# A change to a kernel

A Trainium2 kernel in raw Bass. Each change is traced through the code before it is run; then its result is given, and at the end why.

## The inputs

From the reference program:

~~~python
kernel_name = 'mk_gps_d1_gnn_r32_7830a0'
~~~

The reference program's inputs, by name, type and shape:

~~~text
x: float32 [3125, 256]
src: int32 [53125]
dst: int32 [53125]
edge_type_64: int32 [53125]
L0_gnn_query_emb: float32 [256]
L0_gnn_Wq: float32 [256, 256]
L0_gnn_bq: float32 [256]
L0_gnn_Wk: float32 [256, 256]
L0_gnn_bk: float32 [256]
L0_gnn_Wv: float32 [256, 256]
L0_gnn_bv: float32 [256]
L0_gnn_rel_w: float32 [64, 64]
L0_gnn_Wo: float32 [256, 256]
L0_gnn_bo: float32 [256]
L0_gnn_gamma: float32 [256]
L0_gnn_beta: float32 [256]
L0_mix_Wq: float32 [256, 256]
L0_mix_Wkv: float32 [512, 256]
L0_mix_Wproj: float32 [256, 256]
L0_mix_bproj: float32 [256]
L0_ffn_gate_w: float32 [256, 8]
L0_ffn_gate_b: float32 [8]
L0_ffn_W1: float32 [8, 256, 512]
L0_ffn_b1: float32 [8, 512]
L0_ffn_W2: float32 [8, 512, 256]
L0_ffn_b2: float32 [8, 256]
~~~

## The kernel

This version passes the check below. Parts that the changes do not touch are left out, as marked.

~~~python
from contextlib import ExitStack
import concourse.bass as bass
from concourse import mybir
F32 = mybir.dt.float32
BF16 = mybir.dt.bfloat16
I32 = mybir.dt.int32
ALU = mybir.AluOpType
ACT = mybir.ActivationFunctionType
AX = mybir.AxisListType
P = 128
N = 3125
C = 256
NT = (N + P - 1) // P
# ... lines 14 to 16 left out
H, D = 4, 64
NREL = 64
MD = 32
NS = ET + NT - 1
SC = 2
SP_ = NS // SC
G = 4
CP = 8
NCH = NS // CP
# ... lines 26 to 31 stand in the diff
KVW = C + A
EW = CB_ + 2
BIG = 1.0e30
EPS = 1.0e-5
NEXP, HID = 8, 512
LAST = N - (NT - 1) * P
HC = HID // P
# ... lines 39 to 42 left out
NSLOT = NTILE * SLOTS
PADDST = 4095
assert NTILE % UE == 0 and N % P != 0
assert SC * SP_ == NS and NCH * CP == NS and G == 4 and CB_ * H <= P
class Seq:
    def __init__(self, eng, sem, base=0, per=None):
        self.eng, self.sem, self.base, self.n, self.per = eng, sem, base, 0, per
    def __call__(self, ins):
        ins.then_inc(self.sem, 1)
        self.n += 1
        self.eng.wait_ge(self.sem, self.base + self.n)
    def close(self):
        assert self.per is None or self.n == self.per, (self.n, self.per)
def wait(eng, sem, count):
    if isinstance(count, int) and count <= 0:
        return
    eng.wait_ge(sem, count)
def each_tile(eng, body):
    for i in range(NT):
        body(i, i % 2)
def load_values(nc, engine, ap, high):
    return nc.values_load_multi_w_load_instructions(ap, engines=(engine,), min_val=0, max_val=high,
                                                    skip_runtime_bounds_check_because="the step list holds node blocks only")[1]
def phase_project(nc, sem, T, d):
# ... lines 67 to 79 left out
    X, W, WQM, rstd, nmr = T["X"], T["W"], T["WQM"], T["rstd"], T["nmr"]
# ... lines 81 to 90 left out
    def by_head(t):
        return t.rearrange("p (h d) -> p h d", h=H)
    with nc.Block() as block:
        @block.sync
        def _(sp):
# ... lines 96 to 102 left out
            for j, n in enumerate(("g_Wq", "g_Wk", "g_Wv")):
                sp.dma_start(W[:, :, j * C:(j + 1) * C], d[n].rearrange("(k p) n -> p k n", p=P)).then_inc(s_wg, 16)
            sp.dma_start(W[:, :, 3 * C:5 * C], d["m_WkvT"].rearrange("(k p) n -> p k n", p=P)).then_inc(s_wm, 16)
            sp.dma_start(WQM[:, :, :], d["m_WqT"].rearrange("(k p) n -> p k n", p=P)).then_inc(s_wm, 16)
            for j, n in enumerate(("g_bq", "g_bk", "g_bv")):
                sp.dma_start(T["bias"][:, j * C:(j + 1) * C], d[n].rearrange("(a n) -> a n", a=1).broadcast_to([P, C])).then_inc(s_b, 16)
            for h in range(2):
                sp.dma_start(T["rel"][h * NREL:(h + 1) * NREL, :], d["g_rel_w"]).then_inc(s_b, 16)
            for j, n in enumerate(("g_bo", "m_bproj", "g_beta")):
                sp.dma_start(T["rb"][:, j, :], d[n].rearrange("(a n) -> a n", a=1).broadcast_to([P, C])).then_inc(s_bb, 16)
# ... lines 113 to 125 left out
            for i in range(NT):
                h = i % 2
                sp.wait_ge(s_kvb, 2 * i + 2)
                sp.dma_start(d["kv"][i * P:(i + 1) * P, :], kvb[:, h, :]).then_inc(s_out[h], 16)
# ... lines 130 to 145 left out
        def _(pool):
# ... lines 147 to 152 left out
            for c in range(SC):
                pool.indirect_dma_start(EI[0:SP_, c, :], None, d["edges"], bass.IndirectOffsetOnAxis(ap=T["tI"][0:SP_, c:c + 1], axis=0)).then_inc(s_eg, 16)
            pool.memset(T["ACC"][:, :], 0.0).then_inc(s_id, 1)
# ... lines 156 to 180 left out
        def _(v):
# ... lines 182 to 189 left out
            v.tensor_scalar(T["ident"][:, :], T["iota_f"][:, :], T["iota_p"][:, 0:1], None, ALU.is_equal).then_inc(s_one, 1)
# ... lines 191 to 230 left out
            def normalise(i):
                wait(v, s_t, i - 2)
                wait(v, s_xb, 2 * (i - 2))
                v.tensor_scalar(xnb[:, i % 3, :], X[:, i, :], rstd[:, i:i + 1],
                                nmr[:, i:i + 1], ALU.mult, ALU.add).then_inc(s_xn, 1)
            def step_list():
# ... lines 237 to 241 left out
                v.tensor_tensor(T["bS"][:, :], T["s_f"][:, :], T["cnt"][:, :], ALU.subtract).then_inc(s_bs, 1)
# ... lines 243 to 245 left out
            def block_rows():
                v.wait_ge(s_sp, 2)
                blocks = spread[0:1, :].rearrange("a (c p) -> a c p", c=SC)
                q(v.tensor_scalar(T["qRow"][0:1, :].rearrange("a (p c) -> a c p", c=SC), blocks, float(3 * C), None, ALU.mult))
                q(v.tensor_scalar(T["aRow"][0:1, :].rearrange("a (p c) -> a c p", c=SC), blocks, float(A), None, ALU.mult))
# ... lines 251 to 267 left out
                    q(v.tensor_copy(T["rel3"][:, n, :], T["rel"][:, :]))
# ... lines 269 to 278 left out
            def ends(n, pen, end):
                q(v.tensor_copy(el[:, 2 + n, :], pen[:, :, end]))
                q(v.tensor_copy(PEN[:, :, n, :], pen))
                q(v.memset(PEN[:, :, n, end:end + 1], -BIG))
                q(v.memset(pen[:, :, end:end + 1], 0.0))
# ... lines 284 to 321 left out
            def evacuate(i, h):
                v.wait_ge(s_mm, i + 1)
                wait(v, s_q3, i - 1)
                v.scalar_tensor_tensor(out=qf[:, h, :], in0=ps_n[:, h, 0, 0:C], scalar=0.125,
                                       in1=T["bias"][:, 0:C], op0=ALU.mult, op1=ALU.add).then_inc(s_qf, 1)
# ... lines 327 to 336 left out
                v.tensor_scalar(kb[:, h, :], kb[:, h, :], T["mask"][:, i:i + 1], None, ALU.mult).then_inc(s_k, 1)
# ... lines 338 to 361 left out
        def _(a):
# ... lines 363 to 366 left out
            def copy_turned(i, h):
# ... lines 368 to 371 left out
                a.copy(xnT[:, h, :, :], turned[:, :, :]).then_inc(s_tc, 1)
            def parts(i, h):
# ... lines 374 to 379 left out
                a.copy(vb[:, h, :, 0:P], ps_n[:, h, 2, 0:C].rearrange("p (a c) -> p a c", a=2)).then_inc(s_vb, 1)
# ... lines 381 to 397 left out
        def _(pe):
            def turn(i, h):
# ... lines 400 to 403 left out
                pe.transpose(turned[:, 1, :], xnb[:, i % 3, P:C], T["ident"][:, :]).then_inc(s_t, 1)
# ... lines 405 to 430 left out
            def turn_steps(k, i):
# ... lines 432 to 437 left out
                pe.transpose(side[:, R:2 * R], DL[0:R, c, j * P:(j + 1) * P], T["ident"][0:R, 0:R]).then_inc(s_pe, 1)
# ... lines 439 to 443 left out
            for i in range(NT):
# ... lines 445 to 449 left out
                if i == 0:
                    pe.wait_ge(s_bs, 1)
                    pe.wait_ge(s_tiles, 1)
                    for c in range(SC):
                        m = pe.transpose(spread[0:1, c * SP_:(c + 1) * SP_], T["bS"][0:SP_, c:c + 1], T["ident"][0:SP_, 0:SP_])
# ... lines 455 to 462 left out
def phase_edges(nc, sem, T, d):
    s_g = [sem(f"ed_gathered{n}") for n in range(GS)]
    s_bc = [sem(f"ed_rows{h}") for h in range(2)]
    s_bt = [sem(f"ed_type_rows{h}") for h in range(2)]
    s_bl = [sem(f"ed_breaks{h}") for h in range(2)]
    (s_ix, s_oh, s_u, s_qe, s_ku, s_mu, s_sc, s_pm, s_wv, s_pw, s_o, s_acc, s_rs, s_ld, s_wd, s_ot) = (sem("ed_" + n) for n in
        ("indices", "onehots", "relations", "queries", "modified", "multiplied", "scores", "placements", "weighted", "placed", "products",
         "added", "rescaled", "loads", "weighted_by_vector", "type_onehots"))
    (s_t1, s_t2, s_t3, s_t4, s_ez, s_sm, s_ex, s_lr, s_w) = (sem("sm_" + n) for n in
# ... lines 472 to 484 stand in the diff
        @block.sync
        def _(sp):
            def rows(G_):
                h = G_ % 2
                wait(sp, s_oh, G_ - 1)
                s0 = G_ * G // 2
                sp.dma_start(T["dlb"][:, h, :], d["dl_rows"][s0:s0 + G // 2, :].rearrange("s e -> (s e)").unsqueeze(0).broadcast_to([P, G * P])).then_inc(s_bc[h], 16)
                if h == 0:
                    m = G_ // 2
                    wait(sp, s_ot, m - 1)
                    for j in range(2):
                        s1 = s0 + j * G // 2
                        sp.dma_start(T["tyb"][j * NREL:(j + 1) * NREL, m % 2, :],
                                     d["ty_rows"][s1:s1 + G // 2, :].rearrange("s e -> (s e)").unsqueeze(0).broadcast_to([NREL, G * P])).then_inc(s_bt[m % 2], 16)
            def breaks(c, g):
                wait(sp, s_sm, (c - 1) * SMV)
                sp.dma_start(T["BR"][g::H, c % 2, :, :], d["brk"][c * CB_:(c + 1) * CB_, :].rearrange("r (t e) -> r t e", t=4)).then_inc(s_bl[c % 2], 16)
                sp.dma_start(T["ET"][0:1, c % 2, g, :, 1:CB_ + 1],
                             d["links"][g:g + 1, c * CB_:(c + 1) * CB_].unsqueeze(1).broadcast_to([1, H, CB_])).then_inc(s_bl[c % 2], 16)
            rows(0)
            rows(1)
            sp.dma_start(T["d0"][:, :], d["dl0"][::SP_ // NCH, :].rearrange("n a -> a n").broadcast_to([H, NCH]), allow_slow_non_contiguous=True).then_inc(s_ld, 16)
            for c in range(NCH):
                for g in range(CG):
                    if c * CG + g + 2 < NG:
                        rows(c * CG + g + 2)
                    breaks(c, g)
        @block.gpsimd
        def _(pool):
            for c in range(NCH):
                pool.wait_ge(s_ix, c + 1)
# ... lines 516 to 524 stand in the diff
        def _(a):
            def indices(c):
                if c >= KR:
                    last = (c - KR) * CG + CG - 1
                    a.wait_ge(s_g[last % GS], 16 * G * (last // GS + 1))
                a.copy(T["ixs"][:, c % KR, :], T["SRC"][:, c * CB_:(c + 1) * CB_]).then_inc(s_ix, 1)
            def weigh(p):
                c, x = divmod(p, CP)
                for s in (2 * x, 2 * x + 1):
                    for h in range(H):
                        part = kv[:, c % KR, s, C + h * (D + 1):C + (h + 1) * (D + 1)]
                        m = a.activation(part, part, ACT.Copy, scale=W[:, c % 2, s * H + h:s * H + h + 1])
                m.then_inc(s_wv, 1)
            def blocks(p):
# ... lines 539 to 549 stand in the diff
                wait(a, s_lr, c)
# ... lines 551 to 560 stand in the diff
            for i in range(NCH + 2):
# ... lines 562 to 586 stand in the diff
                h = G_ % 2
                half = slice(h * NREL, (h + 1) * NREL)
                pe.wait_ge(s_ot, G_ // 2 + 1)
                wait(pe, s_ku, G_ - 1)
                for k in range(G):
                    for n in range(3):
                        m = pe.matmul(T["ps_u"][:, h, k * D:(k + 1) * D], T["OT"][half, G_ // 2 % 2, k * P:(k + 1) * P], T["rel3"][half, n, :],
                                      start=(n == 0), stop=(n == 2))
                m.then_inc(s_u, 1)
            def queries(p, at):
                h = p // 2 % 2
                pe.wait_ge(s_oh, p // 2 + 1)
                wait(pe, s_mu, p - 2)
                for k in range(2):
                    for n in range(3):
                        m = pe.matmul(T["ps_qe"][:, p % 3, k, :], T["PT"][:, h, (p % 2 * 2 + k) * P:(p % 2 * 2 + k + 1) * P],
                                      T["Q3"][:, bass.ds(at + n * C, C)], start=(n == 0), stop=(n == 2))
                m.then_inc(s_qe, 1)
            def rows(G_):
                return load_values(nc, mybir.EngineType.PE, T["qRow"][0:1, 2 * G_:2 * G_ + 2], (NT - 1) * 3 * C)
            def blocks(p):
                return load_values(nc, mybir.EngineType.PE, T["aRow"][0:1, p:p + 2], (NT - 1) * A)
            def aggregate(p):
                c, x = divmod(p, CP)
                pe.wait_ge(s_pm, p // 2 + 1)
                if on_vector(p):
# ... lines 613 to 643 stand in the diff
            queries(1, at[1])
            for i in range(NCH + 2):
# ... lines 646 to 675 stand in the diff
                wait(v, s_qe, 2 * (G_ - 1))
                v.tensor_scalar(T["PT"][:, h, :], T["dlb"][:, h, :], T["iota_p"][:, 0:1], None, ALU.is_equal).then_inc(s_oh, 1)
                if h == 0:
                    m = G_ // 2
                    v.wait_ge(s_bt[m % 2], 32 * (m // 2 + 1))
                    v.tensor_scalar(T["OT"][:, m % 2, :], T["tyb"][:, m % 2, :], T["iota_t"][:, 0:1], None, ALU.is_equal).then_inc(s_ot, 1)
            def keys(G_):
                c, g = divmod(G_, CG)
                return kv[:, c % KR, g * G:(g + 1) * G, 0:C]
            def modify(G_):
                v.wait_ge(s_g[G_ % GS], 16 * G * (G_ // GS + 1))
                v.wait_ge(s_u, G_ + 1)
                k = keys(G_).rearrange("p s (h d) -> p s h d", h=H)
                v.tensor_tensor(k, k, T["ps_u"][:, G_ % 2, 0:G * D].rearrange("p (s d) -> p s d", s=G).unsqueeze(2).broadcast_to([P, G, H, D]),
                                ALU.add).then_inc(s_ku, 1)
            def multiply(p):
                v.wait_ge(s_ku, p // 2 + 1)
                v.wait_ge(s_qe, p + 1)
                k = keys(p // 2)[:, p % 2 * 2:p % 2 * 2 + 2, :]
                v.tensor_tensor(k, k, T["ps_qe"][:, p % 3, :, :], ALU.mult).then_inc(s_mu, 1)
            def reduce(G_):
                c, g = divmod(G_, CG)
                v.wait_ge(s_mu, 2 * G_ + 2)
                wait(v, s_t1, c - 1)
                v.tensor_reduce(S[:, c % 2, g * G * H:(g + 1) * G * H].rearrange("p (s h) -> p s h", h=H),
                                keys(G_).rearrange("p s (h d) -> p s h d", h=H), AX.X, ALU.add).then_inc(s_sc, 1)
            def place(p):
                wait(v, s_pw, p - 2)
                v.tensor_tensor(PM[:, p // 2 % 2, :, :], T["iota_f"][:, :].unsqueeze(1).broadcast_to([P, G, P]),
                                T["DC"][:, 2 * p:2 * p + G].unsqueeze(2).broadcast_to([P, G, P]), ALU.is_equal).then_inc(s_pm, 1)
            def weigh(p):
                c, x = divmod(p, CP)
                v.wait_ge(s_w, 2 * c + 2)
                part = kv[:, c % KR, 2 * x:2 * x + 2, C:KVW].rearrange("p s (h d) -> p s h d", h=H)
# ... lines 710 to 721 stand in the diff
            def line(t):
                return t.rearrange("a h s -> a (h s)")
            def turned_line(t):
                return t.rearrange("a (s h) -> a h s", h=H)
            def run_forward(c):
# ... lines 727 to 733 stand in the diff
                wait(v, s_t2, c)
                v.tensor_tensor_scan(SB[:, ::-1], br[:, 1, ::-1], SF[:, ::-1], -BIG, ALU.add, ALU.max).then_inc(s_sm, 1)
            def carry(c):
                br, et = chunk_rows(c)
                v.wait_ge(s_ez, c + 1)
                v.tensor_tensor_scan(line(ec[0:1, 0, :, :]), line(et[:, 0, :, :]), line(ez[0:1, 0, :, :]), -BIG, ALU.add, ALU.max).then_inc(s_sm, 1)
                v.tensor_tensor_scan(line(ec[0:1, 1, :, :])[:, ::-1], line(et[:, 1, :, :])[:, ::-1], line(ez[0:1, 1, :, :])[:, ::-1], -BIG,
                                     ALU.add, ALU.max).then_inc(s_sm, 1)
            def carried(c):
                br, et = chunk_rows(c)
                v.wait_ge(s_sm, c * SMV + 4)
                wait(v, s_t3, c)
                v.tensor_copy(ez[0:1, 0, :, 0:1], ec[0:1, 0, :, CB_:CB_ + 1]).then_inc(s_sm, 1)
                v.tensor_tensor(turned_line(cr[0:1, 0, :]), ec[0:1, 0, :, 0:CB_], et[:, 2, :, 1:CB_ + 1], ALU.add).then_inc(s_sm, 1)
                v.tensor_tensor(turned_line(cr[0:1, 1, :]), ec[0:1, 1, :, 2:EW], et[:, 3, :, 1:CB_ + 1], ALU.add).then_inc(s_sm, 1)
            def carry_in(c, n):
                br, et = chunk_rows(c)
                if n == 0:
                    v.wait_ge(s_t3, c + 1)
# ... lines 753 to 766 stand in the diff
                wait(v, s_t4, c)
                v.wait_ge(s_ex, c + 1)
                v.scalar_tensor_tensor(out=T["LR"][:, :], in0=T["OH"][:, :], scalar=T["SE"][0:H, P:P + 1], in1=T["OH"][:, :],
                                       op0=ALU.mult, op1=ALU.subtract).then_inc(s_lr, 1)
            onehots(0)
            for i in range(NCH + 2):
                for g in range(CG):
                    G_ = i * CG + g
                    p = (i - 2) * CP + 2 * g
                    c = i - 1
                    scored, softmax, summed = G_ < NG, 1 <= i <= NCH, i >= 2
                    if G_ + 1 < NG:
                        onehots(G_ + 1)
                    if softmax and g == 3:
# ... lines 781 to 814 stand in the diff
         "empty_nodes", "empty_added", "messages", "mix_scaled"))
    s_am, s_t, s_tc, s_pr, s_q, s_sq1, s_a1, s_rc1, s_yn, s_yg, s_res, s_sq2, s_a2, s_rc2, s_xf, s_xt, s_gt, s_gc, s_gp, s_e = (sem("cb_" + n) for n in
        ("mix_products", "turned", "turned_copied", "products", "residual_added", "variance", "deviation", "inverse_deviation", "normed",
         "scaled", "residuals", "second_variance", "second_deviation", "second_inverse_deviation", "second_normed", "rows_stored",
         "gate_turned", "gate_copied", "gate_products", "gate_exponents"))
    CT_ = 5
    NC_ = NT // CT_
    INV, ST2, AG2, INV2, GL = 2, 4, 5, 6, 7
    s_vt, s_xr = ([sem(f"cb_{n}{c}") for c in range(NC_)] for n in ("v_rows", "q_and_residual_rows"))
    X, QT, ACC, Y, VB = (T[n] for n in ("X", "QT", "ACC", "Y", "VB"))
    ps_a, ps_t2, ps_y, ps_g, mT, gT, AT, MB = (T[n] for n in ("ps_a2", "ps_t2", "ps_y", "ps_g", "mT", "gT", "AT", "MB"))
    acc3 = ACC[:, :].rearrange("p (t a) -> p t a", a=A)
# ... lines 827 to 831 left out
    def by_head(t):
        return t.rearrange("p t (h d) -> p t h d", h=H)
    def spread(t, c, n):
        return chunk(t, c).unsqueeze(3).broadcast_to([P, CT_, H, n])
    with nc.Block() as block:
        @block.sync
        def _(sp):
            def nodes(c):
                n0, n1 = c * CT_ * P, (c + 1) * CT_ * P
                sp.dma_start(chunk(VB, c), d["kv"][n0:n1, C:KVW].rearrange("(t p) c -> p t c", p=P)).then_inc(s_vt[c], 16)
# ... lines 842 to 847 left out
            sp.dma_start(T["gamma"][:, :], d["g_gamma"].rearrange("(a n) -> a n", a=1).broadcast_to([P, C])).then_inc(s_gw, 16)
            nodes(1)
            sp.dma_start(T["GW"][:, :, :], d["f_gate_w"].rearrange("(k p) n -> p k n", p=P)).then_inc(s_gw, 16)
            sp.dma_start(T["gb"][:, :], d["f_gate_b"].rearrange("(a n) -> a n", a=1).broadcast_to([P, NEXP])).then_inc(s_gw, 16)
            for c in range(2, NC_):
                nodes(c)
            for c in range(NC_):
                sp.wait_ge(s_res, (c + 1) * CT_)
                sp.dma_start(d["acc"][c * CT_ * P:(c + 1) * CT_ * P, :].rearrange("(t p) c -> p t c", p=P), chunk(X, c)).then_inc(s_xt, 16)
# ... lines 857 to 860 left out
        def _(pool):
# ... lines 862 to 865 left out
            def empty_nodes(c):
                pool.wait_ge(s_vt[c], 16)
                pool.tensor_tensor(by_head(chunk(VB, c)), by_head(chunk(VB, c)), spread(T["iz"], c, D + 1), ALU.mult).then_inc(s_pv, 1)
                pool.wait_ge(s_pv, 2 * c - 1)
                pool.tensor_tensor(chunk(acc3, c), chunk(acc3, c), chunk(VB, c), ALU.add).then_inc(s_pv, 1)
            def scale(t):
                pool.wait_ge(s_yn, t + 1)
                pool.tensor_tensor(Y[:, t, :], Y[:, t, :], T["gamma"][:, :], ALU.mult).then_inc(s_yg, 1)
# ... lines 874 to 886 left out
        def _(v):
# ... lines 888 to 899 left out
            for a in range(2):
                v.tensor_tensor(MB[:, a, 4 - 4 * a:4 - 4 * a + P], T["CTX"][:, a, 0:P], T["BD"][:, :], ALU.mult).then_inc(s_cb, 1)
                v.tensor_scalar(MB[:, a, a * P:a * P + 4], T["BD"][:, ::MD], T["CTX"][:, a, P:P + 1], None, ALU.mult).then_inc(s_cb, 1)
# ... lines 903 to 910 left out
            at = {}
# ... lines 912 to 915 left out
            def noted(*key):
                v.wait_ge(s_v, at[key])
# ... lines 918 to 922 left out
            def message(t):
                wait(v, s_pv, 2 * (t // CT_))
                v.tensor_tensor(VB[:, t, 0:C].rearrange("p (h d) -> p h d", h=H), acc3[:, t, :].rearrange("p (h d) -> p h d", h=H)[:, :, 0:D],
                                dn[:, t, :].unsqueeze(2).broadcast_to([P, H, D]), ALU.mult).then_inc(s_ms, 1)
# ... lines 927 to 930 left out
            def scale_mix(i):
                noted("rd", i)
                wait(v, s_t, i - 1)
                v.scalar_tensor_tensor(out=AT[:, i % 2, :].rearrange("p (h d) -> p h d", d=MD), in0=T["rd"][:, i % 2, :].unsqueeze(2).broadcast_to([P, MH, MD]),
                                       scalar=1.0e6, in1=ps_a[:, i % 2, 4:4 + C].rearrange("p (h d) -> p h d", d=MD), op0=ALU.min, op1=ALU.mult).then_inc(s_as, 1)
# ... lines 936 to 948 left out
            def offset(t, norm, signal):
                noted("rs", norm, t)
                v.scalar_tensor_tensor(out=T["nm2"][:, norm, t:t + 1], in0=T["mv2"][:, norm, t, 0:1], scalar=-1.0, in1=T["rs2"][:, norm, t:t + 1],
                                       op0=ALU.mult, op1=ALU.mult).then_inc(signal, 1)
# ... lines 953 to 989 left out
            v.tensor_tensor(LG[:, :, :], LG[:, :, :], b3(mx), ALU.subtract).then_inc(s_e, 1)
# ... lines 991 to 1004 left out
        def _(a):
            def turned(i):
                a.wait_ge(s_t, i + 1)
                wait(a, s_pr, i - 1)
                a.copy(mT[:, i % 2, :, :], ps_t2[:, i % 2, :].rearrange("p (k n) -> p k n", k=4)).then_inc(s_tc, 1)
            def gate_turned(j):
                a.wait_ge(s_gt, j + 1)
                wait(a, s_gp, j - 1)
                a.copy(gT[:, j % 2, :, :], ps_g[:, 0:C].rearrange("p (k n) -> p k n", k=2)).then_inc(s_gc, 1)
# ... lines 1014 to 1093 left out
def phase_route(nc, sem, T, d):
    s_i, s_c, s_v, s_m, s_pe, s_ohh, s_ohl, s_oa, s_ow, s_mm, s_w = (sem("rt_" + n) for n in
# ... lines 1096 to 1106 left out
    with nc.Block() as block:
        @block.sync
        def _(sp):
            for e in range(NEXP):
                w1 = T["W1"][:, e * W1C:(e + 1) * W1C]
                sp.dma_start(w1[:, 0:2 * HID].rearrange("p (k n) -> p k n", k=2), d["f_W1"][e].rearrange("(k p) n -> p k n", p=P)).then_inc(s_w, 16)
                sp.dma_start(w1[:, 2 * HID:W1C], d["f_b1"][e].rearrange("(k p) -> p k", p=P), allow_slow_non_contiguous=True).then_inc(s_w, 16)
                sp.dma_start(T["W2"][:, e * HC * C:(e + 1) * HC * C].rearrange("p (k n) -> p k n", k=HC),
                             d["f_W2"][e].rearrange("(k p) n -> p k n", p=P)).then_inc(s_w, 16)
                sp.dma_start(T["B2"][:, e * C:(e + 1) * C], d["f_b2"][e:e + 1, :].broadcast_to([P, C])).then_inc(s_w, 16)
            sp.wait_ge(s_w, 64 * NEXP)
        @block.gpsimd
        def _(pool):
# ... lines 1120 to 1124 left out
            for k in range(NBLK):
                pool.wait_ge(s_ohh, k + 1)
                pool.tensor_tensor(OX[:, k * BA:(k + 1) * BA, 0, :], OH[:, k * BA:(k + 1) * BA, :],
                                   part(T["asg"], k).unsqueeze(2).broadcast_to([P, BA, NB]), ALU.mult).then_inc(s_oa, 1)
        @block.scalar
        def _(a):
            a.wait_ge(s_i, 4)
            a.copy(T["asg"][:, :], T["as_i"][:, :]).then_inc(s_c, 1)
            a.copy(T["slot"][:, :], T["sl_i"][:, :]).then_inc(s_c, 1)
            a.copy(T["tl"][:, :], T["tl_i"][:, :]).then_inc(s_c, 1)
            a.copy(T["c4"][0:1, :], T["c4_i"][0:1, :]).then_inc(s_c, 1)
# ... lines 1136 to 1141 left out
        def _(v):
# ... lines 1143 to 1166 left out
            def tile_onehots(k):
                v.tensor_tensor(OH[:, k * BA:(k + 1) * BA, :], T["iota_f"][:, 0:NB].unsqueeze(1).broadcast_to([P, BA, NB]),
                                part(T["hi_f"], k).unsqueeze(2).broadcast_to([P, BA, NB]), ALU.is_equal).then_inc(s_ohh, 1)
            def row_onehots(k):
                v.tensor_tensor(OL[:, k * BA:(k + 1) * BA, :], T["iota_f"][:, :].unsqueeze(1).broadcast_to([P, BA, P]),
                                part(T["lo_f"], k).unsqueeze(2).broadcast_to([P, BA, P]), ALU.is_equal).then_inc(s_ohl, 1)
# ... lines 1173 to 1191 left out
            v.scalar_tensor_tensor(out=t1, in0=vv, scalar=0.0, in1=T["slot"][:, :], op0=ALU.is_equal, op1=ALU.mult).then_inc(s_v, 1)
# ... lines 1193 to 1211 left out
def phase_experts(nc, sem, T, d):
# ... lines 1213 to 1231 left out
    with nc.Block() as block:
        @block.sync
        def _(sp):
# ... lines 1235 to 1237 left out
            sp.dma_start(d["out"][0:whole, :].rearrange("(a b) c -> a (b c)", b=13), d["acc"][0:whole, :].rearrange("(a b) c -> a (b c)", b=13)).then_inc(s_out, 16)
            sp.dma_start(d["out"][whole:N, :], d["acc"][whole:N, :]).then_inc(s_out, 16)
            sp.wait_ge(s_out, 32)
        @block.gpsimd
        def _(pool):
            turns = []
            def gather(j, u):
                pool.wait_ge(s_gi, UE * j + u + 1)
                pool.nop(nofuse=True)
                for w in range(HB):
                    pool.indirect_dma_start(XG[:, (u * HB + w) * C:(u * HB + w + 1) * C], None, d["xtab"],
                                            bass.IndirectOffsetOnAxis(ap=T["GX"][:, u, w:w + 1], axis=0)).then_inc(s_gx[u], 16)
# ... lines 1250 to 1271 left out
        def _(a):
            def gather_indices(j, u):
                g = UE * j + u
                wait(a, s_t, g - UE + 1)
                a.copy(T["GX"][:, u, :], T["GI"][:, bass.ds(g * HB, HB)]).then_inc(s_gi, 1)
            def weights(j, u):
                g = UE * j + u
                at = offset(mybir.EngineType.Activation, 0, g, (NEXP - 1) * W1C)
                wait(a, s_hg, (g - 1) * HC)
                a.copy(WB[:, u % 2, :], T["W1"][:, bass.ds(at, W1C)]).then_inc(s_wc, 1)
# ... lines 1282 to 1287 left out
            def tile(j, u, more):
# ... lines 1289 to 1292 left out
                a.copy(T["DX"][:, u, :], T["DI"][:, bass.ds(g * HB, HB)]).then_inc(s_di, 1)
# ... lines 1294 to 1304 left out
        def _(pe):
# ... lines 1306 to 1324 left out
            def tile(j, u, more):
                g = UE * j + u
                at = offset(mybir.EngineType.PE, 1, g, (NEXP - 1) * HC * C)
# ... lines 1328 to 1343 left out
        def _(v):
# ... lines 1345 to 1349 left out
            def tile(j, u, more):
# ... lines 1351 to 1353 left out
                at = offset(mybir.EngineType.DVE, 2, g, (NEXP - 1) * C)
# ... lines 1355 to 1357 left out
                v.tensor_tensor(rows, T["ps_y2"][:, u % YB, 0:C], T["B2"][:, bass.ds(at, C)], ALU.add).then_inc(s_yb, 1)
                v.wait_ge(s_yb, g + 1)
                v.tensor_tensor(rows, rows, T["gate"][:, bass.ds(g, 1)].broadcast_to([P, C]), ALU.mult).then_inc(s_ye, 1)
# ... lines 1361 to 1365 left out
def build(nc, d):
    d["kv"] = nc.dram_tensor("kv", (NT * P, KVW), F32).ap()
# ... lines 1368 to 1375 left out
    d["acc"] = nc.dram_tensor("acc", (NT * P + NSLOT, C), F32).ap()
    with ExitStack() as ctx:
        def sem(name):
            return ctx.enter_context(nc.semaphore(name))
        T = {}
# ... lines 1381 to 1383 left out
        def psum(stack, spec):
            for n, (shape, dt) in spec.items():
                T[n] = stack.enter_context(nc.psum_tensor(n, list(shape), dt))
        sbuf(ctx, {"rstd": ((P, NT), F32), "nmr": ((P, NT), F32),
                   "SEL": ((P, 2, NT, NEXP), F32), "PV": ((P, 2, NT), F32),
                   "CTX": ((P, 2, P + 1), F32), "iota_f": ((P, P), F32), "iota_p": ((P, 1), F32), "ident": ((P, P), F32),
                   "onesr": ((P, P), F32), "zero": ((P, P + 1), F32), "ACC": ((P, NT * A), F32)})
        with ExitStack() as gnn:
            sbuf(gnn, {"SRC": ((P, NS * 2), I32), "DC": ((P, NS * 2), F32), "qRow": ((1, NS), I32), "aRow": ((1, NS), I32),
                       "Q3": ((P, NT * 3 * C), BF16), "rel3": ((P, 3, D), BF16), "rel": ((P, D), F32), "iota_t": ((P, 1), F32),
                       "ET": ((1, 2, 4, H, EW), F32), "EZ": ((1, 2, H, EW), F32), "EC": ((1, 2, H, EW), F32),
                       "SD": ((CB_ * H, P + 1), F32)})
            with ExitStack() as ph:
                sbuf(ph, {"X": ((P, NT, C), F32), "last_i": ((1, ET), I32), "t_i": ((1, ET), I32), "hi": ((1, ET), F32), "st": ((1, ET), F32),
                          "s_i": ((P, SC), I32), "s_f": ((P, SC), F32), "junk": ((P, ET), F32), "cnt": ((P, SC), F32),
                          "bS": ((P, SC), F32), "b128": ((P, SC), F32), "tI": ((P, SC), I32), "EI": ((P, SC, 5 * TE), I32)})
                sbuf(ph, {"W": ((P, 2, 5 * C), F32), "WQM": ((P, 2, C), F32), "qe": ((P, 2), F32), "rb": ((P, 3, C), F32),
                          "bias": ((P, 3 * C), F32), "stats": ((P, NT, 6), F32), "qf": ((P, 2, C), F32), "mv": ((P, NT, 2), F32),
                          "xnb": ((P, 3, C), F32), "xnT": ((P, 2, 2, P), F32), "enT": ((P, 2, 2, P), F32), "kvb": ((P, 2, KVW), F32),
# ... lines 1403 to 1405 left out
                sbuf(ph, {"DL": ((P, SC, TE), F32), "rows": ((P, 2, SC, TE), BF16), "srow": ((P, SC, TE), F32),
                          "BF": ((P, SC, TE), F32), "BB": ((P, SC, TE), F32), "PEN": ((P, SC * 2, 4, P), BF16), "EL": ((P, 4, SC * 2), F32),
                          "low": ((P, P), F32), "dl0": ((P, 2), F32)})
                psum(ph, {"ps_n": ((P, 2, 3, 512), F32), "ps_t": ((P, 512), F32), "ps_c": ((P, 512), F32)})
                phase_project(nc, sem, T, d)
            with ExitStack() as ph:
                sbuf(ph, {"KV": ((P, KR * CB_ * KVW), F32), "ixs": ((P, KR, CB_), I32),
                          "dlb": ((P, 2, G * P), BF16), "tyb": ((P, 2, G * P), BF16),
                          "PT": ((P, 2, G * P), BF16), "OT": ((P, 2, G * P), BF16),
                          "S": ((P, 2, CB_ * H), F32), "WS": ((P, 2, CB_ * H), F32), "PM": ((P, 2, G, P), F32),
                          "BR": ((CB_ * H, 2, 4, P), BF16),
# ... lines 1417 to 1423 stand in the diff
            sbuf(ph, {"X2": ((P, NT, C), F32), "QT": ((P, 2, NT * P), F32), "Y": ((P, NT, C), F32), "VB": ((P, NT, A), F32), "Wo": ((P, 2, C), F32), "WP": ((P, 2, C), F32),
                      "GW": ((P, 2, NEXP), F32), "gb": ((P, NEXP), F32), "gamma": ((P, C), F32),
                      "bd_o": ((P, P), I32), "bd_e": ((P, P), I32), "BD": ((P, P), F32), "MB": ((P, 2, P + 4), F32),
                      "AT": ((P, 2, C), F32), "rd": ((P, 2, C // MD), F32),
                      "iz": ((P, NT, H), F32), "dn": ((P, NT, H), F32), "stats2": ((P, 2, 2, 6), F32),
                      "mv2": ((P, 2, NT, 2), F32), "rs2": ((P, 2, NT), F32), "nm2": ((P, 2, NT), F32), "eps": ((P, 1), F32), "mT": ((P, 2, 4, P), F32), "gT": ((P, 2, 2, P), F32), "LG": ((P, NT, NEXP), F32),
                      "mx": ((P, NT), F32), "eq": ((P, NT, NEXP), F32),
                      "rank": ((P, NEXP), F32), "rank_i": ((P, NEXP), I32)})
            psum(ph, {"ps_s2": ((P, 2 * C), F32), "ps_a2": ((P, 2, 512), F32), "ps_t2": ((P, 2, 512), F32), "ps_y": ((P, 2, 2 * C), F32),
# ... lines 1433 to 1435 left out
        with ExitStack() as ffn:
# ... lines 1437 to 1439 left out
            with ExitStack() as ph:
                sbuf(ph, {"Msel": ((P, NT, NEXP), BF16), "INC": ((P, NEXP * NT), F32), "POS": ((P, NEXP * NT), F32),
# ... lines 1442 to 1448 left out
                psum(ph, {"ps_m": ((P, 2, 512), F32), "ps_inv": ((P, 512), F32)})
                phase_route(nc, sem, T, d)
            with ExitStack() as ph:
                sbuf(ph, {"XG": ((P, UE * SLOTS * C // P), F32), "YG": ((P, UE * SLOTS * C // P), F32), "GX": ((P, UE, HB), I32),
                          "DX": ((P, UE, HB), I32), "WB": ((P, 2, W1C), F32), "XT": ((P, 2, 2, SLOTS), F32), "HT": ((P, 2, HC, SLOTS), F32)})
                psum(ph, {"ps_h": ((P, HC, 512), F32), "ps_x": ((P, 2, 512), F32), "ps_y2": ((P, 2 * HB, 512), F32)})
# ... lines 1455 to 1485 left out
~~~

## The check

Each version is built for the chip and then run in the instruction-level simulator with its race detector on. The run must end, and the outputs must be finite and agree with the reference within bounds. A version can fail by a data race, a semaphore race, a deadlock, NaN or inf, wrong values, a read of memory that it has not written, or a refusal by the build. The simulator fills memory that was never written with NaN and refuses most reads of bytes that still belong to an earlier tile. The race detector takes semaphore waits and drains, with what follows from them, as order. Queue order serves between TensorE's matmuls and transposes, except in the row-tile case below; on another engine it does not order a compute instruction's write after an earlier compute instruction's read, whatever the distance. It also counts as data races, when nothing orders them, two engines on one PSUM bank and 32-partition quadrant, reads included; two matmuls from different row tiles of one tiling mode into one bank and quadrant; and two Pool instructions in which different Q7 cores both read or both write the same 16 partitions, the cores being counted from each operand's start partition. A wait on an engine's compute instruction covers its earlier compute instructions. Most reads of SBUF or PSUM bytes last written under another tensor's name are refused, padding included.

## Change 1, to the kernel above

~~~diff
--- before.py
+++ after.py
@@ -26,6 +26,7 @@
 CG = 2 * CP // G
 CB_ = 2 * CP
 KR = 3
+RO = 3
 GS = 6
 AHEAD = 3
 A = C + H
@@ -472,13 +473,24 @@
         ("scores_turned", "ends_turned", "carries_turned", "weights_turned", "ends", "vector", "exp", "factors", "weights"))
     NG = NCH * CG
     NP = NCH * CP
-    KV, S, W, PM, ACC, ps_s = (T[n] for n in ("KV", "S", "WS", "PM", "ACC", "ps_s"))
+    KV, S, W, PM, ACC = (T[n] for n in ("KV", "S", "WS", "PM", "ACC"))
     B = CB_ * H
+    ps_s = T["ps_u"][:, 0, 256:512]
+    TURNED, ENDS, WEIGHTS, FACTORS, CARRIES = (slice(0, P), slice(P, P + 2 * B), slice(P, P + B), slice(P + B, P + B + H), P + B + H)
     kv = KV[:, :].rearrange("p (r s w) -> p r s w", r=KR, w=KVW)
     SMV = 12
     VP = (NCH - 2) * CP
     def on_vector(p):
         return p >= VP and p % 2 == 1
+    def kept_by_vector(p):
+        return p % CP == CP - 1 and p != NP - 1
+    def wait_kept(eng, p):
+        if p < 0:
+            return
+        if kept_by_vector(p):
+            eng.wait_ge(s_rs, (p + 1) // CP)
+        else:
+            eng.wait_ge(s_acc, p + 1 - p // CP)
     def by_head(t):
         return t.rearrange("p (h d) -> p h d", h=H)
     with nc.Block() as block:
@@ -516,9 +528,10 @@
                 for g in range(CG):
                     if c < KR:
                         wait(pool, s_ku, c * CG + g - AHEAD + 1)
-                    wait(pool, s_o, (c - KR) * CP + 2 * g + 2)
                     for k in range(G):
                         n = g * G + k
+                        if k % 2 == 0:
+                            wait(pool, s_pw, (c - KR) * CP + 2 * g + k // 2 + 1)
                         pool.indirect_dma_start(kv[:, c % KR, n, :], None, d["kv"],
                                                 bass.IndirectOffsetOnAxis(ap=T["ixs"][:, c % KR, n:n + 1], axis=0)).then_inc(s_g[(c * CG + g) % GS], 16)
         @block.scalar
@@ -539,11 +552,11 @@
                 return load_values(nc, mybir.EngineType.Activation, T["aRow"][0:1, p:p + 2], (NT - 1) * A)
             def keep_sums(p, at):
                 a.wait_ge(s_o, p + 1)
-                a.copy(ACC[:, bass.ds(at, A)], T["ps_o"][:, p % 2, 0:A]).then_inc(s_acc, 1)
+                a.copy(ACC[:, bass.ds(at, A)], T["ps_o"][:, p % RO, 0:A]).then_inc(s_acc, 1)
             def ends(c):
                 a.wait_ge(s_t2, c + 1)
                 wait(a, s_sm, (c - 1) * SMV + 6)
-                a.copy(T["EZ"][0:1, :, :, 1:CB_ + 1], ps_s[0:1, P:P + 2 * B].rearrange("a (t s h) -> a t h s", t=2, h=H)).then_inc(s_ez, 1)
+                a.copy(T["EZ"][0:1, :, :, 1:CB_ + 1], ps_s[0:1, ENDS].rearrange("a (t s h) -> a t h s", t=2, h=H)).then_inc(s_ez, 1)
             def exponents(c):
                 a.wait_ge(s_sm, c * SMV + 11)
                 wait(a, s_t4, c)
@@ -551,10 +564,10 @@
                 a.activation(T["SE"][:, :], T["SD"][:, :], ACT.Exp).then_inc(s_ex, 1)
             def weights(c):
                 a.wait_ge(s_t4, c + 1)
-                wait(a, s_o, (c - 1) * CP)
-                wait(a, s_rs, c)
-                a.copy(W[:, c % 2, :], ps_s[:, 264:264 + B]).then_inc(s_w, 1)
-                a.copy(T["RR"][:, :], ps_s[:, 258:258 + H]).then_inc(s_w, 1)
+                wait(a, s_pw, (c - 1) * CP)
+                wait(a, s_rs, c - 1)
+                a.copy(W[:, c % 2, :], ps_s[:, WEIGHTS]).then_inc(s_w, 1)
+                a.copy(T["RR"][:, :], ps_s[:, FACTORS]).then_inc(s_w, 1)
                 a.wait_ge(s_w, 2 * c + 2)
             for c in range(KR):
                 indices(c)
@@ -562,25 +575,27 @@
                 for g in range(CG):
                     p = (i - 2) * CP + 2 * g
                     if i >= 2:
-                        at = blocks(p)
+                        if p >= 2:
+                            at = blocks(p - 2)
                         weigh(p)
-                        if p:
-                            keep_sums(p - 1, before)
-                    if 1 <= i <= NCH:
-                        if g == 1:
-                            ends(i - 1)
+                        if p >= 2:
+                            keep_sums(p - 2, at[0])
+                    if g == 1 and 1 <= i <= NCH:
+                        ends(i - 1)
                     if i >= 2:
                         if not on_vector(p + 1):
                             weigh(p + 1)
-                        keep_sums(p, at[0])
-                        before = at[1]
+                        if p >= 2 and not kept_by_vector(p - 1):
+                            keep_sums(p - 1, at[1])
                     if g == 2 and 1 <= i <= NCH:
                         exponents(i - 1)
                     if g == 1 and i >= 1 and i + 2 < NCH:
                         indices(i + 2)
                 if 1 <= i <= NCH:
                     weights(i - 1)
-            keep_sums(NP - 1, before)
+            at = blocks(NP - 2)
+            for k in range(2):
+                keep_sums(NP - 2 + k, at[k])
         @block.tensor
         def _(pe):
             def relations(G_):
@@ -613,31 +628,30 @@
                     pe.wait_ge(s_wd, (p - VP) // 2 + 1)
                 else:
                     pe.wait_ge(s_wv, p + 1 if p < VP else VP + (p - VP) // 2 + 1)
-                wait(pe, s_acc, p - 1)
+                wait_kept(pe, p - RO)
                 for k in range(2):
-                    m = pe.matmul(T["ps_o"][:, p % 2, 0:A], PM[:, p // 2 % 2, p % 2 * 2 + k, :], kv[:, c % KR, 2 * x + k, C:KVW], start=(k == 0), stop=False)
+                    m = pe.matmul(T["ps_o"][:, p % RO, 0:A], PM[:, p // 2 % 2, p % 2 * 2 + k, :], kv[:, c % KR, 2 * x + k, C:KVW], start=(k == 0), stop=False)
                 m.then_inc(s_pw, 1)
             def add_sums(p, at):
-                wait(pe, s_acc, p)
-                pe.wait_ge(s_rs, p // CP + 1)
-                pe.matmul(T["ps_o"][:, p % 2, 0:A], T["ident"][:, :], ACC[:, bass.ds(at, A)], start=False, stop=True).then_inc(s_o, 1)
+                wait_kept(pe, p - 1)
+                pe.matmul(T["ps_o"][:, p % RO, 0:A], T["ident"][:, :], ACC[:, bass.ds(at, A)], start=False, stop=True).then_inc(s_o, 1)
             def turn_scores(c):
                 pe.wait_ge(s_sc, (c + 1) * CG)
                 wait(pe, s_w, 2 * c)
-                pe.transpose(ps_s[0:B, 0:P], S[:, c % 2, :], T["ident"][:, :]).then_inc(s_t1, 1)
+                pe.transpose(ps_s[0:B, TURNED], S[:, c % 2, :], T["ident"][:, :]).then_inc(s_t1, 1)
             def turn_ends(c):
                 pe.wait_ge(s_sm, c * SMV + 2)
                 pe.transpose(ps_s[0:1, P:P + B], T["SB"][:, P - 1:P], T["ident"][0:B, 0:B])
                 pe.transpose(ps_s[0:1, P + B:P + 2 * B], T["SB"][:, 0:1], T["ident"][0:B, 0:B]).then_inc(s_t2, 1)
             def turn_carries(c):
                 pe.wait_ge(s_sm, c * SMV + 7)
-                pe.transpose(ps_s[0:B, 256:257], T["CR"][0:1, 0, :], T["ident"][0:1, 0:1])
-                pe.transpose(ps_s[0:B, 257:258], T["CR"][0:1, 1, :], T["ident"][0:1, 0:1]).then_inc(s_t3, 1)
+                pe.transpose(ps_s[0:B, CARRIES:CARRIES + 1], T["CR"][0:1, 0, :], T["ident"][0:1, 0:1])
+                pe.transpose(ps_s[0:B, CARRIES + 1:CARRIES + 2], T["CR"][0:1, 1, :], T["ident"][0:1, 0:1]).then_inc(s_t3, 1)
             def turn_weights(c):
                 pe.wait_ge(s_ex, c + 1)
-                pe.transpose(ps_s[:, 264:264 + B], T["SE"][:, 0:P], T["ident"][0:B, 0:B])
+                pe.transpose(ps_s[:, WEIGHTS], T["SE"][:, 0:P], T["ident"][0:B, 0:B])
                 pe.wait_ge(s_lr, c + 1)
-                pe.matmul(ps_s[:, 258:258 + H], T["LR"][:, :], T["ident"][0:H, 0:H], start=True, stop=True).then_inc(s_t4, 1)
+                pe.matmul(ps_s[:, FACTORS], T["LR"][:, :], T["ident"][0:H, 0:H], start=True, stop=True).then_inc(s_t4, 1)
             at = rows(0)
             relations(0)
             queries(0, at[0])
@@ -646,30 +660,38 @@
                 for g in range(CG):
                     p = (i - 2) * CP + 2 * g
                     G_ = i * CG + g + 1
-                    if 1 <= i <= NCH:
-                        (turn_scores, turn_ends, turn_carries, lambda c: None)[g](i - 1)
+                    softmax = 1 <= i <= NCH
                     if G_ < NG:
                         at = rows(G_)
+                    if p >= 2:
+                        to = blocks(p - 2)
+                    if G_ < NG:
                         relations(G_)
-                    if p >= 1:
-                        add_sums(p - 1, before)
+                    if softmax and g == 1:
+                        turn_ends(i - 1)
+                    if softmax and g == 2:
+                        turn_carries(i - 1)
+                    if p >= 2:
+                        add_sums(p - 2, to[0])
                     if G_ < NG:
                         queries(2 * G_, at[0])
+                    if softmax and g == 0:
+                        turn_scores(i - 1)
                     if p >= 0:
-                        to = blocks(p)
                         aggregate(p)
-                        add_sums(p, to[0])
-                        before = to[1]
+                    if p >= 2:
+                        add_sums(p - 1, to[1])
+                    if softmax and g == 3:
+                        turn_weights(i - 1)
                     if G_ < NG:
                         queries(2 * G_ + 1, at[1])
-                    if 1 <= i <= NCH and g == 3:
-                        turn_weights(i - 1)
                     if p >= 0:
                         aggregate(p + 1)
-            add_sums(NP - 1, before)
+            to = blocks(NP - 2)
+            for k in range(2):
+                add_sums(NP - 2 + k, to[k])
         @block.vector
         def _(v):
-            v.wait_ge(s_ld, 16)
             def onehots(G_):
                 h = G_ % 2
                 v.wait_ge(s_bc[h], 16 * (G_ // 2 + 1))
@@ -710,12 +732,12 @@
                 w = W[:, c % 2, 2 * x * H:(2 * x + 2) * H].rearrange("p (s h) -> p s h", h=H)
                 v.tensor_tensor(part, part, w.unsqueeze(3).broadcast_to([P, 2, H, D + 1]), ALU.mult).then_inc(s_wd, 1)
             def rescale(c):
-                at = load_values(nc, mybir.EngineType.DVE, T["aRow"][0:1, c * CP:c * CP + 1], (NT - 1) * A)[0]
+                p = c * CP - 1
+                at = load_values(nc, mybir.EngineType.DVE, T["aRow"][0:1, p:p + 1], (NT - 1) * A)[0]
                 v.wait_ge(s_w, 2 * c + 2)
-                wait(v, s_acc, c * CP)
-                acc = by_head(ACC[:, bass.ds(at, A)])
-                v.scalar_tensor_tensor(out=acc, in0=T["RR"][:, :].unsqueeze(2).broadcast_to([P, H, D + 1]), scalar=1.0, in1=acc,
-                                       op0=ALU.add, op1=ALU.mult).then_inc(s_rs, 1)
+                v.wait_ge(s_o, p + 1)
+                v.scalar_tensor_tensor(out=by_head(ACC[:, bass.ds(at, A)]), in0=T["RR"][:, :].unsqueeze(2).broadcast_to([P, H, D + 1]), scalar=1.0,
+                                       in1=by_head(T["ps_o"][:, p % RO, 0:A]), op0=ALU.add, op1=ALU.mult).then_inc(s_rs, 1)
             ez, ec, cr, SF, SB, SM, SD = (T[n] for n in ("EZ", "EC", "CR", "SF", "SB", "SM", "SD"))
             def chunk_rows(c):
                 return T["BR"][:, c % 2, :, :], T["ET"][0:1, c % 2, :, :, :]
@@ -727,7 +749,7 @@
                 br, et = chunk_rows(c)
                 v.wait_ge(s_bl[c % 2], 16 * 2 * H * (c // 2 + 1))
                 v.wait_ge(s_t1, c + 1)
-                v.tensor_tensor_scan(SF[:, :], br[:, 0, :], ps_s[0:B, 0:P], -BIG, ALU.add, ALU.max).then_inc(s_sm, 1)
+                v.tensor_tensor_scan(SF[:, :], br[:, 0, :], ps_s[0:B, TURNED], -BIG, ALU.add, ALU.max).then_inc(s_sm, 1)
             def run_backward(c):
                 br, et = chunk_rows(c)
                 v.wait_ge(s_sm, c * SMV + 1)
@@ -753,14 +775,16 @@
                     v.wait_ge(s_sm, c * SMV + 7)
                 else:
                     v.wait_ge(s_sm, c * SMV + 8)
-                v.scalar_tensor_tensor(out=SM[:, :], in0=br[:, 2 + n, :], scalar=ps_s[0:B, 256 + n:257 + n], in1=(SM if n else SB)[:, :],
+                v.scalar_tensor_tensor(out=SM[:, :], in0=br[:, 2 + n, :], scalar=ps_s[0:B, CARRIES + n:CARRIES + n + 1], in1=(SM if n else SB)[:, :],
                                        op0=ALU.add, op1=ALU.max).then_inc(s_sm, 1)
             def differences(c):
                 v.wait_ge(s_sm, c * SMV + 9)
                 wait(v, s_ex, c)
-                v.tensor_tensor(SD[0:H, P:P + 1], ps_s[0:H, 256:257], SM[0:H, 0:1], ALU.subtract).then_inc(s_sm, 1)
-                v.tensor_tensor(SD[:, 0:P], ps_s[0:B, 0:P], SM[:, :], ALU.subtract).then_inc(s_sm, 1)
+                v.tensor_tensor(SD[0:H, P:P + 1], ps_s[0:H, CARRIES:CARRIES + 1], SM[0:H, 0:1], ALU.subtract).then_inc(s_sm, 1)
+                v.tensor_tensor(SD[:, 0:P], ps_s[0:B, TURNED], SM[:, :], ALU.subtract).then_inc(s_sm, 1)
             def first_rows(c):
+                if c == 0:
+                    v.wait_ge(s_ld, 16)
                 v.tensor_scalar(T["OH"][:, :], T["iota_f"][0:H, :], T["d0"][:, c:c + 1], None, ALU.is_equal).then_inc(s_sm, 1)
             def factors(c):
                 v.wait_ge(s_sm, c * SMV + 12)
@@ -781,34 +805,34 @@
                         first_rows(c)
                     if scored:
                         modify(G_)
-                    if softmax and g == 2:
-                        carry_in(c, 0)
                     if softmax and g == 3:
                         factors(c)
                     if summed:
                         place(p)
-                    if softmax and g == 0:
-                        run_forward(c)
                     if softmax and g == 2:
-                        carry_in(c, 1)
+                        carry_in(c, 0)
                     if scored:
                         multiply(2 * G_)
                     if softmax and g == 2:
-                        differences(c)
+                        carry_in(c, 1)
                     if summed and on_vector(p + 1):
                         weigh(p + 1)
                     if scored:
                         multiply(2 * G_ + 1)
-                    if summed and g == 0:
-                        rescale(i - 2)
+                    if softmax and g == 0:
+                        run_forward(c)
+                    if softmax and g == 1:
+                        carry(c)
+                    if softmax and g == 2:
+                        differences(c)
+                    if scored:
+                        reduce(G_)
                     if softmax and g == 0:
                         run_backward(c)
                     if softmax and g == 1:
-                        carry(c)
-                    if scored:
-                        reduce(G_)
-                    if softmax and g == 1:
                         carried(c)
+                    if i > 2 and g == 0:
+                        rescale(i - 2)
 def phase_combine(nc, sem, T, d):
     s_wo, s_wp, s_gw, s_i, s_v, s_cb, s_iz, s_pv, s_ms, s_as = (sem("cb_" + n) for n in
         ("message_weights", "mix_weights", "gate_weights", "iota", "vector", "context_blocks",
@@ -1417,7 +1441,7 @@
                           "CR": ((1, 2, CB_ * H), F32), "SF": ((CB_ * H, P), F32), "SB": ((CB_ * H, P), F32), "SM": ((CB_ * H, P), F32),
                           "SE": ((CB_ * H, P + 1), F32), "OH": ((H, P), F32), "LR": ((H, P), F32),
                           "d0": ((H, NCH), F32), "RR": ((P, H), F32)})
-                psum(ph, {"ps_qe": ((P, 3, 2, C), F32), "ps_u": ((P, 2, 512), F32), "ps_o": ((P, 2, 512), F32), "ps_s": ((P, 512), F32)})
+                psum(ph, {"ps_qe": ((P, 3, 2, C), F32), "ps_u": ((P, 2, 512), F32), "ps_o": ((P, RO, 512), F32)})
                 phase_edges(nc, sem, T, d)
         sbuf(ctx, {"LT": ((P, P), BF16), "onesb": ((P, P), BF16), "keep": ((P, NEXP, NT), F32), "row_real": ((P, 1), F32), "row_pad": ((P, 1), F32)})
         with ExitStack() as ph:
~~~

### Trace

1. Hunks in order.
- `RO = 3` added.
- `ps_s` becomes `T["ps_u"][:, 0, 256:512]`. With B = 64: TURNED 0:128, ENDS 128:256, WEIGHTS 128:192, FACTORS 192:196, CARRIES 196 and 197.
- `kept_by_vector`, `wait_kept` added (`s_rs`, `s_acc`).
- Pool: gather waits on `s_pw` per pair instead of `s_o`.
- Scalar: `ps_o` slot `p % RO`; `weights` waits on `s_pw` and `s_rs >= c - 1`; `keep_sums` lags by two and skips p = 7, 15, ...
- Tensor: `wait_kept` in `aggregate` and `add_sums`; new offsets; loop reordered.
- Vector: `s_ld` wait moved; `rescale` reads `ps_o`; loop reordered.
- `psum`: `ps_o` grows to three banks, `ps_s` removed.

2. PSUM total. `ps_qe` is 3 x 2 x 256 fp32 = 6 KiB, `ps_u` 4 KiB, `ps_o` 6 KiB: 16 KiB, eight banks of 2 KiB. It fits exactly.

3. What shares a bank now? `ps_u[:, 0, :]` is 512 fp32, one bank. `relations(G_)` writes `ps_u[:, h, k * D:(k + 1) * D]`, columns 0:256, with `h = G_ % 2`; for even G_ that is the bank of `ps_s`. `modify(G_)` reads `ps_u[:, G_ % 2, 0:G * D]`. Both cover 128 partitions. The Trainium skill, "PSUM — Partial Sum Buffer", states that two engines on one bank and quadrant collide even on disjoint columns and even when both read. So each `ps_s` access must be ordered against `relations` and `modify` of even G_. CG = 4. Tensor trip (i, g) has G_ = 4i + g + 1, even at g = 1, 3. Vector trip (i, g) has G_ = 4i + g, even at g = 0, 2. Steps 4 to 9 run i = 1, c = 0.

4. `turn_scores(0)`, tensor (1,0), against `modify(4)`, vector (1,0). Its own wait `s_sc >= 4` covers only `reduce(3)`. Just before it stands `queries(10)` with `wait(pe, s_mu, p - 2)` = 8, which is `multiply(7)` in vector (0,3), earlier than `modify(4)`. `relations(5)` waits `s_ku >= G_ - 1` = 4. `modify(G_)` raises `s_ku` to G_ + 1, so 4 is `modify(3)`. `queries(10)` also waits `s_oh >= 6`: `onehots(5)`, at the head of vector (1,0), ahead of `modify(4)` in the queue; it covers earlier instructions only. `relations(5)` waits `s_ot >= 3`, from `onehots(4)` in vector (0,3). No wait of the tensor engine reaches `modify(4)`.

5. The other direction: is `modify(4)` after `turn_scores(0)`? It waits `s_g` and `s_u >= 5`, `relations(4)` in tensor (0,3), earlier than the transpose. The vector engine's wait `s_t1 >= 1` is in `run_forward(0)`, which comes later in the trip. `onehots(5)` waits `s_qe >= 8`, `queries(7)` in tensor (0,2), and on `dlb` rows whose DMA waits `s_oh >= 4`. `s_g` for G_ = 4: pool waits `s_ix >= 2` and `s_ku >= 2`; the `s_pw` count is (1 - 3) * 8 + 1 < 0 and is skipped. None follows `s_t1`. So the transpose into `ps_s[0:64, 0:128]`, quadrants 0 and 1 of the bank, and the read of columns 0:256 on all partitions by `modify(4)` are unordered. In the original `ps_s` had its own bank, so the pair did not meet. This is a bank conflict, at every i from 1 to NCH - 1.

6. Recheck of the counts in step 4. `multiply(p)` raises `s_mu` to p + 1; 8 is p = 7. `multiply(8)`, which follows `modify(4)` through `s_ku >= 5`, would need 9, and that is the wait of `queries(11)`, placed after `turn_scores`. With `ps_qe` slot `p % 3`, `queries(10)` overwrites the slot of p = 7, which agrees with 8. The finding stands. At i = 1, p = -8, so `aggregate` and `add_sums` add no waits; `rows(5)` is a register load.

7. `relations(6)`, tensor (1,1), against `run_forward(0)` reading TURNED in vector (1,0). It waits `s_ku >= 5` (`modify(4)`) and `s_ot >= 4`, from `onehots(6)` at the head of vector (1,1), after `run_forward(0)`. A wait covers earlier instructions: ordered. `turn_ends(0)` follows `relations(6)` in the tensor queue.

8. `ends(0)` on scalar reads ENDS after `s_t2 >= 1`. `modify(6)` in vector (1,2) follows `carry(0)` with `s_ez >= 1`: ordered. `turn_carries(0)` writes columns 196, 197, inside ENDS, after `s_sm >= 7`, behind `carry(0)`: ordered. Against `modify(6)`: `relations(7)` waits `s_ku >= 6`, `modify(5)`; `s_sm >= 7` is `carried(0)` at the end of vector (1,1). `modify(6)` waits `s_u >= 7`, `relations(6)`; the `s_t3` wait sits in `carry_in(0, 0)` after it. `turn_carries(0)` writes partitions 0:64 of the bank while `modify(6)` reads it, a second unordered pair.

9. `relations(8)`, tensor (1,3), waits `s_ot >= 5`, `onehots(8)` in vector (1,3), after `differences(0)`: ordered. `weights(0)` on scalar reads WEIGHTS and FACTORS after `s_t4 >= 1`. `modify(8)` in vector (2,0) waits `s_u >= 9`, `relations(8)`, which precedes `turn_weights(0)`; the first `s_w` wait on vector at this point is in `rescale(1)` at i = 3. `turn_weights(0)` waits `s_lr >= 1` only before its matmul. So `modify(8)` is unordered with that matmul and with the scalar copies: a third pair.

10. Written-bits. `relations` uses `start=(n == 0)` per k, and the three matmuls of a group are consecutive in the queue, so no transpose clears bits inside a group. Data outside the written columns is kept.

11. `ps_o` ring counts. `keep_sums` skips p = 7, 15, ...; `s_acc` after p = 8 is 8 = 9 - 1, after NP - 1 it is NP - (NCH - 1), equal to `p + 1 - p // CP`. `rescale(1)` handles p = 7 and gives `s_rs` = 1 = 8 // 8. `aggregate(10)` reuses slot 1 of p = 7 after `wait_kept(7)`.

12. Deadlock? `add_sums(7)` is in tensor (3,0) after `aggregate(8)`; `rescale(1)` at the end of vector (3,0) waits `s_o >= 8` and `s_w >= 4`, `weights(1)` at the end of scalar i = 2 with `s_rs >= 0`. `aggregate(8)` needs `place(8)`, earlier in vector (3,0). `queries(27)` needs `multiply(24)`, also earlier. `add_sums(8)` waits `s_rs >= 1` in tensor (3,1). No cycle appears. `weights(2)` overwrites `RR` after `s_rs >= 1`.

13. `rescale` takes one PSUM tensor input on the vector engine, which is legal. Pool overwrites `kv` after `s_pw`, raised by its last reader `aggregate`.

14. Weighing. The build fits and no cycle was found. The unordered pair of steps 4 and 5 is met at i = 1, before any output, and does not depend on schedule since no wait orders it; steps 8 and 9 add more. The run is expected to stop on a data race on the first bank of `ps_u`.

Verdict before the run: it fails with a data race (chance of passing: 4 in 100).

### Result

The version failed with a data race.

~~~text
PsumBankConflict: PSUM bank conflict (core 0): PE WRITE(ps_u) and the earlier DVE READ(ps_u) both use PSUM bank 3, partitions 0-31, and nothing orders them: the earlier instruction is DVE instruction #347 and engine PE is only synchronized with DVE instructions through #346.
Prior Instruction I-20041 : DVE TensorTensor wait:S[ed_relations]>=5 out=[dt.float32@KV_set+8256:[[24768, 128], [516, 4], [1, 256]]] in=[dt.float32@KV_set+8256:[[24768, 128], [516, 4], [1, 256]], dt.float32@ps_u_set:[[1024, 128], [64, 4], [0, 4], [1, 64]]] op=AluOpType.add  update:S[ed_modified]++1
Current Instruction I-9074 :  PE Matmult wait:S[ed_scores]>=4 out=[dt.float32@ps_u_set+256:[[1024, 64], [1, 128]]] in=[dt.float32@ident_set:[[128, 128], [1, 128]], dt.float32@S_set:[[128, 128], [1, 64]]] start_tensor_calc=True stop_tensor_calc=True is_transpose=True tile_size=(128, 64) tile_position=(0, 0)  update:S[sm_scores_turned]++1
~~~

## Trying a fix

Steps 4 and 5 found it: I-9074 is `turn_scores(0)`, waiting `ed_scores` >= 4; I-20041 is `modify(4)`, waiting `ed_relations` >= 5, DVE #347 where PE knows #346. `ps_s` in bank 3 needs that order, and orders for the further pairs of steps 8 and 9.

~~~diff
--- before.py
+++ after.py
@@ -638,4 +638,5 @@
             def turn_scores(c):
                 pe.wait_ge(s_sc, (c + 1) * CG)
+                pe.wait_ge(s_ku, min((c + 1) * CG + 1, NG))
                 wait(pe, s_w, 2 * c)
                 pe.transpose(ps_s[0:B, TURNED], S[:, c % 2, :], T["ident"][:, :]).then_inc(s_t1, 1)
@@ -646,4 +647,5 @@
             def turn_carries(c):
                 pe.wait_ge(s_sm, c * SMV + 7)
+                pe.wait_ge(s_ku, min((c + 1) * CG + 3, NG))
                 pe.transpose(ps_s[0:B, CARRIES:CARRIES + 1], T["CR"][0:1, 0, :], T["ident"][0:1, 0:1])
                 pe.transpose(ps_s[0:B, CARRIES + 1:CARRIES + 2], T["CR"][0:1, 1, :], T["ident"][0:1, 0:1]).then_inc(s_t3, 1)
@@ -708,4 +710,6 @@
                 v.wait_ge(s_g[G_ % GS], 16 * G * (G_ // GS + 1))
                 v.wait_ge(s_u, G_ + 1)
+                if G_ % CG == 0:
+                    wait(v, s_w, 2 * (G_ // CG - 1))
                 k = keys(G_).rearrange("p s (h d) -> p s h d", h=H)
                 v.tensor_tensor(k, k, T["ps_u"][:, G_ % 2, 0:G * D].rearrange("p (s d) -> p s d", s=G).unsqueeze(2).broadcast_to([P, G, H, D]),
~~~

`turn_scores` now follows `modify(4i)`, `turn_carries` follows `modify(4i + 2)`, and `modify(4i)` follows `weights(i - 2)`, hence `turn_weights(i - 2)`. The minimum with NG keeps the last chunk's waits reachable. Neither `modify` call needs the transpose held for it, and `weights(i - 2)` needs nothing from trip i, so no cycle appears. Remaining risk: `rescale` now scales the preceding step's block, which rests on left-out data preparation. Chance of passing: 87 in 100.

The patched version passed the check.

The pass confirms that the new waits complete and that the check finds no race, refusal or wrong value left; the patched version was not run on a chip. The patch cures the fault and keeps the shared bank. It gives up overlap: `turn_scores` and `turn_carries` wait for `modify`, and `modify(4i)` waits for `weights(i - 2)`. No run tested any of the three hunks alone. The forecast's worry about `rescale` rested on left-out data preparation.

## Why change 1 failed

The Trainium skill, "PSUM — Partial Sum Buffer", gives the rule that decides the case: two engines on one bank and quadrant collide even at disjoint columns. By that page a chip raises `PSUM_COLLISION` and readers mostly get wrong data when the two overlap in time; not run on a chip. Before the change `ps_s` had a bank of its own, so the same waits were enough.

The trace in hindsight. Steps 4 and 5 decided it: they named `turn_scores(0)` against `modify(4)`, the pair in the message, and `onehots(5)` as the last vector work the tensor engine had waited on. Step 5's `s_ku >= 2` and the counts in steps 11 and 12 use `AHEAD`, `CP` and `CG`, all printed. The message bears out step 2: the build accepted eight banks. The check stopped before it could report the pairs of steps 8 and 9. The patched version orders them too, by the wait on `s_ku` in `turn_carries` and the wait on `s_w` in `modify`, but no run shows what each pair does without its wait.

To carry over. When a change frees a PSUM bank by moving one tensor into the unused columns of another, pair every access to the first with every other engine's access to the second on shared quadrants, and find the semaphore waits or drains, direct or through another engine, that order each pair. Disjoint columns do not separate them.
